# A change to a kernel

A Trainium2 kernel in raw Bass. Each change is traced through the code before it is run; then its result is given, and at the end why.

## The inputs

From the reference program:

~~~python
kernel_name = 'mk_macaron_d1_jaxref_r8_368061'
_drawn_inputs = setup_inputs
def setup_inputs(seed: int=0):
    np.random.seed(seed)
    _w = jnp.asarray
    def _L0_attn_setup():
        import jax, jax.numpy as jnp
        import numpy as np
        B, T, D = (8, 512, 128)
        def log_g(x):
            return jnp.where(x >= 0, jnp.log(jnp.maximum(x, 0) + 0.5), -jax.nn.softplus(-x))
        key = jax.random.key(seed)
        kx, kf, ki, kh = jax.random.split(key, 4)
        s = 1.0 / np.sqrt(D).astype(np.float32)
        return {'x': jax.random.normal(kx, (B, T, D), dtype=jnp.float32), 'Wf': jax.random.normal(kf, (D, D), dtype=jnp.float32) * s, 'Wi': jax.random.normal(ki, (D, D), dtype=jnp.float32) * s, 'Wh': jax.random.normal(kh, (D, D), dtype=jnp.float32) * s}
    _L0_attn_in = _L0_attn_setup()
    def _L0_ffn_setup():
        import jax, jax.numpy as jnp
        import numpy as np
        EPS = 1e-08
        def _ternary_linear(x, w):
            alpha = jnp.mean(jnp.abs(w))
            w_t = jnp.sign(w) * (jnp.abs(w) > 0.5 * alpha).astype(w.dtype)
            w_q = w + jax.lax.stop_gradient(w_t - w)
            d = x.shape[-1]
            rms = jnp.sqrt(jnp.sum(x * x, axis=-1, keepdims=True)) / jnp.sqrt(jnp.asarray(d, x.dtype))
            x_norm = x / (rms + EPS)
            return jnp.einsum('bsd,fd->bsf', x_norm, w_q)
        key = jax.random.key(seed)
        k1, k2, k3 = jax.random.split(key, 3)
        d_model, d_ff = (128, 512)
        B, S = (4, 512)
        x = jax.random.normal(k1, (B, S, d_model), dtype=jnp.float32)
        w_up = jax.random.normal(k2, (d_ff, d_model), dtype=jnp.float32) * 0.02
        w_down = jax.random.normal(k3, (d_model, d_ff), dtype=jnp.float32) * 0.02
        return {'x': x, 'w_up': w_up, 'w_down': w_down}
    _L0_ffn_in = _L0_ffn_setup()
    _d = {'L0_attn_x': _L0_attn_in['x'], 'L0_attn_Wf': _L0_attn_in['Wf'], 'L0_attn_Wi': _L0_attn_in['Wi'], 'L0_attn_Wh': _L0_attn_in['Wh'], 'L0_ffn_w_up': _L0_ffn_in['w_up'], 'L0_ffn_w_down': _L0_ffn_in['w_down']}
    _x0 = _d['L0_attn_x']
    _d['L0_attn_x'] = jax.random.normal(jax.random.fold_in(jax.random.key(seed), 1), (32, 256, 128), dtype=_x0.dtype)
    del _x0
    return _d
def setup_inputs(seed=0):
    import zlib
    import numpy as np
    out = dict(_drawn_inputs(seed))
    spreads = {}
    factors = {}
    for name, (base, spread) in spreads.items():
        noise = np.random.default_rng([zlib.crc32(name.encode()), seed]).standard_normal(out[name].shape)
        drawn = base * np.exp(spread * noise) if base else spread * noise
        out[name] = jnp.asarray(drawn.astype(out[name].dtype))
    for name, factor in factors.items():
        out[name] = (out[name] * factor).astype(out[name].dtype)
    return out
~~~

## The kernel

This version passes the check below.

~~~python
from contextlib import ExitStack
import concourse.bass as bass
from concourse import mybir
F32 = mybir.dt.float32
F16 = mybir.dt.float16
BF16 = mybir.dt.bfloat16
ALU = mybir.AluOpType
ACT = mybir.ActivationFunctionType
AXIS = mybir.AxisListType
P = 128
TILES = 4
GT = TILES * P
LN_EPS = 1e-5
RMS_EPS = 1e-8
H_SPLIT = 0.5
XN_SPLIT = 4096.0
POOL_TILES = 2
HALF = P // 2
OFF_DIAGONAL = -float(2 ** 60)
def build_macaron(nc, x_in, w_f, w_i, w_h, w_up, w_down, x_out):
    batch, seq, d = x_in.shape
    dff = w_up.shape[0]
    chunks = dff // P
    tiles = batch * seq // P
    groups = tiles // TILES
    assert d == P and chunks == 4 and GT % seq == 0 and groups % 2 == 0
    x_src = x_in.rearrange("b s d -> (b s) d").rearrange("(n p) d -> p n d", p=P)
    x_dst = x_out.rearrange("b s d -> (b s) d").rearrange("(n p) d -> p n d", p=P)
    with ExitStack() as ctx:
        def sb(name, shape, dt=F32):
            return ctx.enter_context(nc.sbuf_tensor(name, shape, dt))
        def sem(name):
            return ctx.enter_context(nc.semaphore(name))
        X = sb("X", [P, tiles, d])
        ident = sb("ident", [P, P])
        ident16 = sb("ident16", [P, P], BF16)
        off_diag = sb("off_diag", [P, TILES, HALF], BF16)
        ones = sb("ones", [P, P])
        half = sb("half", [P, 4 * TILES])
        minus_half = sb("minus_half", [P, TILES])
        up_raw = sb("up_raw", [P, chunks, d])
        down_raw = sb("down_raw", [P, dff])
        gate_raw = sb("gate_raw", [P, 3, d])
        below = sb("below", [P, dff])
        up_t = sb("up_t", [P, dff])
        down_t = sb("down_t", [P, dff])
        abs_sum = sb("abs_sum", [P, 2])
        limit = sb("limit", [P, 4])
        up_w = sb("up_w", [P, dff], F16)
        down_w = sb("down_w", [P, chunks, d], F16)
        down_w_half = sb("down_w_half", [P, chunks, d], F16)
        gate_w = sb("gate_w", [P, 3, d])
        st = sb("st", [P, 3, 2, TILES, 6])
        mv = [sb(f"mv{l}", [P, tiles, 3]) for l in range(3)]
        neg_mean = [sb(f"neg_mean{l}", [P, tiles]) for l in range(3)]
        shift = sb("shift", [P, tiles])
        rstd = [sb(f"rstd{l}", [P, tiles]) for l in range(3)]
        var_eps = sb("var_eps", [P, 2, TILES])
        root = [sb(f"root{l}", [P, 2, 2 * TILES, 2]) for l in range(3)]
        den = [sb(f"den{l}", [P, 2, 2 * TILES]) for l in range(3)]
        xn = sb("xn", [P, 2, TILES, d])
        xt_hi = sb("xt_hi", [P, 2, GT], F16)
        xt_lo = sb("xt_lo", [P, 2, GT], F16)
        h_hi = sb("h_hi", [P, 2, chunks, GT], F16)
        h_lo = sb("h_lo", [P, 2, chunks, GT], F16)
        square_junk = sb("square_junk", [P, 2, TILES, P], BF16)
        ssq = sb("ssq", [P, 2, TILES])
        rms = sb("rms", [P, 2, TILES])
        rms_den = sb("rms_den", [P, 4, TILES])
        y_scale = sb("y_scale", [P, 2, TILES])
        xt = sb("xt", [P, 2, GT])
        sig_h = sb("sig_h", [P, 2, GT])
        sig_i = sb("sig_i", [P, 2, GT])
        cand = sb("cand", [P, 2, GT])
        inject = sb("inject", [P, 2, GT])
        hidden = sb("hidden", [P, 2, GT])
        T = ctx.enter_context(nc.psum_tensor("T", [P, GT], F32))
        G = ctx.enter_context(nc.psum_tensor("G", [P, TILES, P], F32))
        U01 = ctx.enter_context(nc.psum_tensor("U01", [P, 2, GT], F32))
        U23 = ctx.enter_context(nc.psum_tensor("U23", [P, 2, GT], F32))
        Y = ctx.enter_context(nc.psum_tensor("Y", [P, 2, TILES, d], F32))
        U = [U01, U23]
        Z = [[U01[:, 0, :], U01[:, 1, :], U23[:, 0, :]],
             [U23[:, 1, :], Y[:, 0].rearrange("p t d -> p (t d)"), Y[:, 1].rearrange("p t d -> p (t d)")]]
        O = G
        x_loaded = [sem(f"x_loaded{g}") for g in range(groups)]
        x_stored = sem("x_stored")
        w_up_loaded, w_down_loaded, w_gate_loaded = sem("w_up_loaded"), sem("w_down_loaded"), sem("w_gate_loaded")
        consts_set, ident_zero = sem("consts_set"), sem("ident_zero")
        wsum_done, wtotal_done, limit_done = sem("wsum_done"), sem("wtotal_done"), sem("limit_done")
        mask_done = sem("mask_done")
        below_done, ternary_done = sem("below_done"), sem("ternary_done")
        w_turned, w_taken = sem("w_turned"), sem("w_taken")
        stats_done = [sem(f"stats_done{l}") for l in range(3)]
        mv_done = [sem(f"mv_done{l}") for l in range(3)]
        var_set = [sem(f"var_set{l}") for l in range(3)]
        root_done = [sem(f"root_done{l}") for l in range(3)]
        den_done = [sem(f"den_done{l}") for l in range(3)]
        rstd_done = [sem(f"rstd_done{l}") for l in range(3)]
        shift_done, xn_act_ready = sem("shift_done"), sem("xn_act_ready")
        xn_ready, xt_ready, xt_taken, hi_ready = sem("xn_ready"), sem("xt_ready"), sem("xt_taken"), sem("hi_ready")
        up_ready, gelu_done = sem("up_ready"), sem("gelu_done")
        h_hi_done, h_lo_done, w_halved = sem("h_hi_done"), sem("h_lo_done"), sem("w_halved")
        gram_done, ssq_done, rms_ready = sem("gram_done"), sem("ssq_done"), sem("rms_ready")
        rms_den_done, y_scale_done = sem("rms_den_done"), sem("y_scale_done")
        down_done, ffn_added = sem("down_done"), sem("ffn_added")
        gate_ready, sig_done, cand_done = sem("gate_ready"), sem("sig_done"), sem("cand_done")
        inject_done, scan_done = sem("inject_done"), sem("scan_done")
        turned_back, rnn_added = sem("turned_back"), sem("rnn_added")
        block = ctx.enter_context(nc.Block())
        def cols(g, n=TILES):
            return slice(g * TILES, g * TILES + n)
        def links(l):
            singles = 4 if l == 0 else groups
            return [(l, g, 1) for g in range(singles)] + [(l, g, 2) for g in range(singles, groups, 2)]
        def link_of(l, g):
            return next(i for i, (_, first, n) in enumerate(links(l)) if first <= g < first + n)
        def by_both(n):
            return groups + 2 <= n < 2 * groups
        def of_ffn(F):
            return F % groups
        @block.sync
        def _(sp):
            for g in range(groups):
                if g == 2:
                    sp.wait_ge(w_up_loaded, 16)
                    sp.wait_ge(w_down_loaded, 16)
                sp.dma_start(X[:, cols(g), :], x_src[:, cols(g), :]).then_inc(x_loaded[g], 16)
            for g in range(groups):
                sp.wait_ge(ffn_added, groups + g + 1)
                sp.dma_start(x_dst[:, cols(g), :], X[:, cols(g), :]).then_inc(x_stored, 16)
            sp.wait_ge(x_stored, 16 * groups)
        @block.gpsimd
        def _(pool):
            eng = nc.gpsimd
            eng.memset(ident[:], 0.0).then_inc(ident_zero, 1)
            eng.memset(ones[:], 1.0).then_inc(consts_set, 1)
            eng.memset(half[:], 0.5).then_inc(consts_set, 1)
            eng.memset(minus_half[:], -0.5).then_inc(consts_set, 1)
            pool.wait_ge(ident_zero, 1)
            eng.affine_select(out=ident[:], in_=ident[:], compare_op=ALU.not_equal, fill=1.0, base=0,
                              pattern=[[-1, P]], channel_multiplier=1).then_inc(consts_set, 1)
            def gram_constants():
                eng.memset(ident16[:], 0.0).then_inc(ident_zero, 1)
                eng.memset(off_diag[:], OFF_DIAGONAL).then_inc(ident_zero, 1)
                pool.wait_ge(ident_zero, 3)
                eng.affine_select(out=ident16[:], in_=ident16[:], compare_op=ALU.not_equal, fill=1.0, base=0,
                                  pattern=[[-1, P]], channel_multiplier=1).then_inc(consts_set, 1)
                for n in range(2):
                    eng.affine_select(out=off_diag[:], in_=off_diag[:], compare_op=ALU.not_equal, fill=0.0, base=-n * HALF,
                                      pattern=[[0, TILES], [-1, HALF]], channel_multiplier=1).then_inc(mask_done, 1)
                    pool.wait_ge(mask_done, n + 1)
            def ln_roots(i, l, first, n):
                w, par = n * TILES, i % 2
                pool.wait_ge(mv_done[l], i + 1)
                eng.tensor_scalar(mv[l][:, cols(first, w), 2], mv[l][:, cols(first, w), 1], RMS_EPS ** 2, LN_EPS * RMS_EPS ** 2,
                                  ALU.mult, ALU.add).then_inc(var_set[l], 1)
                eng.tensor_scalar(neg_mean[l][:, cols(first, w)], mv[l][:, cols(first, w), 0], -1.0, 1.0,
                                  ALU.mult, ALU.mult).then_inc(var_set[l], 1)
                pool.wait_ge(var_set[l], 2 * (i + 1))
                eng.tensor_tensor(root[l][:, par, 0:w, :], mv[l][:, cols(first, w), 1:3], half[:, 0:2 * w].rearrange("p (t e) -> p t e", e=2),
                                  ALU.pow).then_inc(root_done[l], 1)
                pool.wait_ge(root_done[l], i + 1)
                eng.tensor_tensor(den[l][:, par, 0:w], root[l][:, par, 0:w, 0], root[l][:, par, 0:w, 1],
                                  ALU.add).then_inc(den_done[l], 1)
            def rnn_scales(g):
                pool.wait_ge(var_set[1], 2 * (g + 1))
                eng.tensor_tensor(rstd[1][:, cols(g)], var_eps[:, g % 2, :], minus_half[:],
                                  ALU.pow).then_inc(rstd_done[1], 1)
                pool.wait_ge(rstd_done[1], g + 1)
                eng.tensor_tensor(shift[:, cols(g)], neg_mean[1][:, cols(g)], rstd[1][:, cols(g)],
                                  ALU.mult).then_inc(shift_done, 1)
            def norm(n):
                l, g = divmod(n, groups)
                pool.wait_ge(rstd_done[l], link_of(l, g) + 1)
                if n >= 2:
                    pool.wait_ge(xt_ready, n - 1)
                for t in range(POOL_TILES if by_both(n) else TILES):
                    c = g * TILES + t
                    m = eng.tensor_scalar(xn[:, n % 2, t, :], X[:, c, :], neg_mean[l][:, c:c + 1], rstd[l][:, c:c + 1],
                                          ALU.add, ALU.mult)
                m.then_inc(xn_ready, 1)
            def rms_step(F):
                par = F % 2
                pool.wait_ge(ssq_done, F + 1)
                eng.tensor_tensor(rms[:, par, :], ssq[:, par, :], half[:, 0:TILES], ALU.pow).then_inc(rms_ready, 1)
                pool.wait_ge(rms_ready, F + 1)
                eng.tensor_scalar(rms_den[:, F % 4, :], rms[:, par, :], 2.0 / dff ** 0.5, 2.0 * H_SPLIT * RMS_EPS,
                                  ALU.mult, ALU.add).then_inc(rms_den_done, 1)
            def inject_step(g):
                pool.wait_ge(cand_done, g + 1)
                pool.wait_ge(sig_done, 3 * g + 2)
                if g >= 2:
                    pool.wait_ge(scan_done, g - 1)
                eng.tensor_tensor(inject[:, g % 2, :], sig_i[:, g % 2, :], cand[:, g % 2, :], ALU.mult).then_inc(inject_done, 1)
            gram_constants()
            ln_roots(0, *links(0)[0])
            norm(0)
            ln_roots(1, *links(0)[1])
            norm(1)
            ln_roots(2, *links(0)[2])
            for s in range(0, 3 * groups):
                k, r, q = s, s - groups, s - 2 * groups
                if 0 <= k - 2 < groups:
                    rms_step(k - 2)
                if 0 <= q - 2 < groups:
                    rms_step(q - 2 + groups)
                if s + 2 < 3 * groups:
                    norm(s + 2)
                if 0 <= r < groups:
                    inject_step(r)
                if 0 <= s - 12 < groups:
                    rnn_scales(s - 12)
                if k == 0:
                    ln_roots(3, *links(0)[3])
                if k + 4 < groups and k % 2 == 1:
                    ln_roots(link_of(0, k + 3), *links(0)[link_of(0, k + 3)])
                if 0 <= s - 28 < groups:
                    ln_roots(link_of(2, s - 28), *links(2)[link_of(2, s - 28)])
            rms_step(2 * groups - 2)
            rms_step(2 * groups - 1)
        @block.scalar
        def _(act):
            eng = nc.scalar
            eng.dma_start(up_raw[:], w_up.rearrange("(c p) d -> p c d", p=P)).then_inc(w_up_loaded, 16)
            eng.dma_start(down_raw[:], w_down).then_inc(w_down_loaded, 16)
            for n, w in enumerate((w_h, w_i, w_f)):
                eng.dma_start(gate_raw[:, n, :], w).then_inc(w_gate_loaded, 16)
            act.preload_act_table(ACT.Gelu)
            def high_part(F):
                n = F if F < groups else F + groups
                act.wait_ge(xt_ready, n + 1)
                if F >= 2:
                    act.wait_ge(up_ready, 2 * F - 2)
                eng.mul(xt_hi[:, F % 2, :], T[:], XN_SPLIT).then_inc(hi_ready, 1)
            def rnn_moments(g):
                act.wait_ge(mv_done[1], g + 1)
                if g >= 2:
                    act.wait_ge(rstd_done[1], g - 1)
                eng.activation(var_eps[:, g % 2, :], mv[1][:, cols(g), 1], ACT.Copy, bias=LN_EPS).then_inc(var_set[1], 1)
                eng.mul(neg_mean[1][:, cols(g)], mv[1][:, cols(g), 0], -1.0).then_inc(var_set[1], 1)
            def norm_tile(n, t):
                g = n - groups
                act.wait_ge(shift_done, g + 1)
                act.wait_ge(xt_ready, n - 1)
                c = g * TILES + t
                eng.activation(xn[:, n % 2, t, :], X[:, c, :], ACT.Identity, bias=shift[:, c:c + 1],
                               scale=rstd[1][:, c:c + 1]).then_inc(xn_act_ready, 1)
            def gelu(F, part):
                act.wait_ge(up_ready, 2 * F + part + 1)
                eng.activation(U[part][:], U[part][:], ACT.Gelu, scale=1.0 / XN_SPLIT).then_inc(gelu_done, 1)
            def h_high(F, part):
                act.wait_ge(gelu_done, 2 * F + part + 1)
                if F >= 2:
                    act.wait_ge(down_done, F - 1)
                eng.mul(h_hi[:, F % 2, 2 * part:2 * part + 2, :], U[part][:], H_SPLIT).then_inc(h_hi_done, 1)
            def copy_turned(g):
                act.wait_ge(xt_ready, groups + g + 1)
                if g >= 2:
                    act.wait_ge(gate_ready, 3 * (g - 1))
                eng.copy(xt[:, g % 2, :], T[:]).then_inc(xt_taken, 1)
            def gate(g, n):
                act.wait_ge(gate_ready, 3 * g + n + 1)
                if n == 1 and g >= 2:
                    act.wait_ge(inject_done, g - 1)
                out = (sig_h[:, g % 2, :], sig_i[:, g % 2, :], Z[g % 2][2])[n]
                eng.activation(out, Z[g % 2][n], ACT.Sigmoid).then_inc(sig_done, 1)
            def turned(n):
                if groups <= n < 2 * groups:
                    copy_turned(n - groups)
                elif n < 3 * groups:
                    high_part(n if n < groups else n - groups)
            def sum_squares(F):
                act.wait_ge(gram_done, F + 1)
                if F >= 2:
                    act.wait_ge(rms_ready, F - 1)
                for t in range(TILES):
                    m = eng.activation(square_junk[:, F % 2, t, 0:HALF], G[:, t, 0:HALF], ACT.Relu, accum_out=ssq[:, F % 2, t:t + 1])
                m.then_inc(ssq_done, 1)
            def ffn(F, n_next):
                gelu(F, 0)
                turned(n_next)
                h_high(F, 0)
                gelu(F, 1)
                h_high(F, 1)
                if F not in (0, groups):
                    sum_squares(F - 1)
            act.wait_ge(w_turned, 1)
            eng.copy(up_w[:], Y[:, 0].rearrange("p t d -> p (t d)")).then_inc(w_taken, 1)
            high_part(0)
            act.wait_ge(w_turned, 2)
            eng.copy(gate_w[:], G[:, 0:3, :]).then_inc(w_taken, 1)
            for k in range(groups):
                if k == 1:
                    act.wait_ge(w_turned, 3)
                    eng.copy(down_w[:], Y[:, 1]).then_inc(w_taken, 1)
                ffn(k, k + 1)
                if k >= 11:
                    rnn_moments(k - 11)
            act.preload_act_table(ACT.Sigmoid)
            for r in range(groups):
                turned(groups + r + 1)
                if by_both(groups + r + 2):
                    norm_tile(groups + r + 2, 2)
                gate(r, 0)
                gate(r, 1)
                if by_both(groups + r + 2):
                    norm_tile(groups + r + 2, 3)
                gate(r, 2)
                if r == 0:
                    sum_squares(groups - 1)
                if r + 5 < groups:
                    rnn_moments(r + 5)
            act.preload_act_table(ACT.Gelu)
            for k in range(groups):
                ffn(groups + k, 2 * groups + k + 1)
            sum_squares(2 * groups - 1)
        @block.tensor
        def _(pe):
            pe.wait_ge(consts_set, 4)
            pe.wait_ge(wsum_done, 2)
            pe.matmul(G[:, 0, 0:2], ones[:], abs_sum[:], start=True, stop=True).then_inc(wtotal_done, 1)
            pe.wait_ge(ternary_done, 1)
            for c in range(chunks):
                m = pe.transpose(Y[:, 0, c, :], up_t[:, c * P:(c + 1) * P], ident[:])
            m.then_inc(w_turned, 1)
            def turn(n):
                pe.wait_ge(xn_ready, n + 1)
                if by_both(n):
                    pe.wait_ge(xn_act_ready, 2 * (n - groups - 1))
                if n >= 1:
                    pe.wait_ge(xt_taken, n)
                for t in range(TILES):
                    m = pe.transpose(T[:, t * P:(t + 1) * P], xn[:, n % 2, t, :], ident[:])
                m.then_inc(xt_ready, 1)
            def up(F, part):
                n = F if F < groups else F + groups
                if part == 0:
                    pe.wait_ge(xt_taken, n + 1)
                if F == 0:
                    pe.wait_ge(w_taken, 1)
                elif F == groups:
                    pe.wait_ge(sig_done, 3 * groups - 4 + 2 * part)
                    pe.wait_ge(cand_done, groups - 1 + part)
                    if part == 1:
                        pe.wait_ge(scan_done, groups - 1)
                else:
                    pe.wait_ge(h_lo_done, 2 * F + part - 1)
                for c in range(2):
                    f0 = (2 * part + c) * P
                    pe.matmul(U[part][:, c, :], up_w[:, f0:f0 + P], xt_hi[:, F % 2, :], start=True, stop=False)
                    m = pe.matmul(U[part][:, c, :], up_w[:, f0:f0 + P], xt_lo[:, F % 2, :], start=False, stop=True)
                m.then_inc(up_ready, 1)
            def gram(F):
                par = F % 2
                pe.wait_ge(h_lo_done, 2 * F + 2)
                if F == 0:
                    pe.wait_ge(consts_set, 5)
                    pe.wait_ge(mask_done, 2)
                    pe.wait_ge(w_taken, 2)
                elif F == groups:
                    pe.wait_ge(rnn_added, groups)
                if F >= 1:
                    pe.wait_ge(ssq_done, F)
                for n in range(2):
                    pe.matmul(G[n * HALF:(n + 1) * HALF, :, 0:HALF], ident16[:, n * HALF:(n + 1) * HALF], off_diag[:],
                              start=True, stop=False, tile_position=(0, n * HALF))
                for t in range(TILES):
                    for c in range(chunks):
                        last = t == TILES - 1 and c == chunks - 1
                        for right in (h_hi, h_lo):
                            for n in range(2):
                                i = slice(t * P + n * HALF, t * P + (n + 1) * HALF)
                                m = pe.matmul(G[n * HALF:(n + 1) * HALF, t, 0:HALF], h_hi[:, par, c, i], right[:, par, c, i],
                                              start=False, stop=last and right is h_lo, tile_position=(0, n * HALF))
                m.then_inc(gram_done, 1)
            def down(F):
                par = F % 2
                if F == 0:
                    pe.wait_ge(w_halved, 1)
                if F >= 2:
                    pe.wait_ge(ffn_added, F - 1)
                for t in range(TILES):
                    for c in range(chunks):
                        for part, w in ((h_hi, down_w), (h_lo, down_w_half)):
                            m = pe.matmul(Y[:, par, t, :], part[:, par, c, t * P:(t + 1) * P], w[:, c, :],
                                          start=(c == 0 and part is h_hi), stop=(c == chunks - 1 and part is h_lo))
                m.then_inc(down_done, 1)
            def gates(g):
                pe.wait_ge(xt_taken, groups + g + 1)
                if g >= 2:
                    pe.wait_ge(cand_done, g - 1)
                    pe.wait_ge(sig_done, 3 * (g - 1))
                    pe.wait_ge(scan_done, g - 1)
                elif g == 0:
                    pe.wait_ge(h_lo_done, 2 * groups)
                for n in range(3):
                    if g == 1 and n >= 1:
                        pe.wait_ge(ffn_added, groups - 2 + n)
                    pe.matmul(Z[g % 2][n], gate_w[:, n, :], xt[:, g % 2, :], start=True, stop=True).then_inc(gate_ready, 1)
            def turn_back(g):
                pe.wait_ge(scan_done, g + 1)
                if g == 0:
                    pe.wait_ge(ssq_done, groups)
                else:
                    pe.wait_ge(rnn_added, g)
                for t in range(TILES):
                    m = pe.transpose(O[:, t, :], hidden[:, g % 2, t * P:(t + 1) * P], ident[:])
                m.then_inc(turned_back, 1)
            turn(0)
            pe.wait_ge(w_gate_loaded, 48)
            pe.wait_ge(limit_done, 1)
            for n in range(3):
                m = pe.transpose(G[:, n, :], gate_raw[:, n, :], ident[:])
            m.then_inc(w_turned, 1)
            up(0, 0)
            turn(1)
            up(0, 1)
            pe.wait_ge(ternary_done, 2)
            for c in range(chunks):
                m = pe.transpose(Y[:, 1, c, :], down_t[:, c * P:(c + 1) * P], ident[:])
            m.then_inc(w_turned, 1)
            for k in range(1, groups):
                up(k, 0)
                turn(k + 1)
                up(k, 1)
                gram(k - 1)
                down(k - 1)
            for r in range(groups):
                turn(groups + r + 1)
                gates(r)
                if r >= 1:
                    turn_back(r - 1)
                if r == 0:
                    gram(groups - 1)
                    down(groups - 1)
            up(groups, 0)
            turn(2 * groups + 1)
            up(groups, 1)
            turn_back(groups - 1)
            for k in range(1, groups):
                up(groups + k, 0)
                if k + 1 < groups:
                    turn(2 * groups + k + 1)
                up(groups + k, 1)
                gram(groups + k - 1)
                down(groups + k - 1)
            gram(2 * groups - 1)
            down(2 * groups - 1)
        @block.vector
        def _(dve):
            vec = nc.vector
            def weight_sum(n):
                dve.wait_ge((w_up_loaded, w_down_loaded)[n], 16)
                vec.tensor_reduce(abs_sum[:, n:n + 1], down_raw[:] if n else up_raw[:].rearrange("p c d -> p (c d)"),
                                  AXIS.X, ALU.add, apply_absolute_value=True).then_inc(wsum_done, 1)
            def weight_limits():
                dve.wait_ge(wtotal_done, 1)
                for n in range(2):
                    for sign in range(2):
                        m = vec.tensor_scalar(limit[:, 2 * n + sign:2 * n + sign + 1], G[:, 0, n:n + 1],
                                              (0.5 if sign == 0 else -0.5) / (dff * d), None, ALU.mult)
                m.then_inc(limit_done, 1)
                dve.wait_ge(limit_done, 1)
            def ternary_below(n, raw):
                if n:
                    dve.wait_ge(ternary_done, n)
                vec.tensor_scalar(below[:], raw, limit[:, 2 * n + 1:2 * n + 2], None, ALU.is_lt).then_inc(below_done, 1)
            def ternary(n, raw, out):
                dve.wait_ge(below_done, n + 1)
                vec.scalar_tensor_tensor(out=out[:], in0=raw, scalar=limit[:, 2 * n:2 * n + 1], in1=below[:],
                                         op0=ALU.is_gt, op1=ALU.subtract).then_inc(ternary_done, 1)
            def stats(l, g):
                dve.wait_ge(x_loaded[g], 16)
                for t in range(TILES):
                    m = vec.bn_stats(st[:, l, g % 2, t, :], X[:, g * TILES + t, :])
                m.then_inc(stats_done[l], 1)
            def mean_var(l, g):
                dve.wait_ge(stats_done[l], g + 1)
                for t in range(TILES):
                    m = vec.bn_aggr(mv[l][:, g * TILES + t, 0:2], st[:, l, g % 2, t, :])
                _, first, n = links(l)[link_of(l, g)]
                if g == first + n - 1:
                    m.then_inc(mv_done[l], 1)
            def scales(i, l, first, n):
                dve.wait_ge(den_done[l], i + 1)
                vec.reciprocal(rstd[l][:, cols(first, n * TILES)], den[l][:, i % 2, 0:n * TILES]).then_inc(rstd_done[l], 1)
            def low_part(F):
                dve.wait_ge(hi_ready, F + 1)
                vec.scalar_tensor_tensor(out=xt_lo[:, F % 2, :], in0=T[:], scalar=XN_SPLIT, in1=xt_hi[:, F % 2, :],
                                         op0=ALU.mult, op1=ALU.subtract).then_inc(xt_taken, 1)
            def h_low(F, part):
                dve.wait_ge(h_hi_done, 2 * F + part + 1)
                vec.scalar_tensor_tensor(out=h_lo[:, F % 2, 2 * part:2 * part + 2, :], in0=h_hi[:, F % 2, 2 * part:2 * part + 2, :],
                                         scalar=-1.0 / H_SPLIT, in1=U[part][:], op0=ALU.mult, op1=ALU.add).then_inc(h_lo_done, 1)
            def halve_down():
                dve.wait_ge(w_taken, 3)
                vec.tensor_scalar(down_w_half[:], down_w[:], H_SPLIT, None, ALU.mult).then_inc(w_halved, 1)
            def scale_y(F):
                dve.wait_ge(rms_den_done, F + 1)
                vec.reciprocal(y_scale[:, F % 2, :], rms_den[:, F % 4, :]).then_inc(y_scale_done, 1)
            def add_ffn(F):
                dve.wait_ge(y_scale_done, F + 1)
                dve.wait_ge(down_done, F + 1)
                for t in range(TILES):
                    xt_ = X[:, of_ffn(F) * TILES + t, :]
                    m = vec.scalar_tensor_tensor(out=xt_, in0=Y[:, F % 2, t, :], scalar=y_scale[:, F % 2, t:t + 1], in1=xt_,
                                                 op0=ALU.mult, op1=ALU.add)
                m.then_inc(ffn_added, 1)
            def candidate(g):
                dve.wait_ge(sig_done, 3 * g + 1)
                if g >= 2:
                    dve.wait_ge(inject_done, g - 1)
                vec.scalar_tensor_tensor(out=cand[:, g % 2, :], in0=Z[g % 2][0], scalar=0.5, in1=sig_h[:, g % 2, :],
                                         op0=ALU.add, op1=ALU.max).then_inc(cand_done, 1)
            def scan(g):
                dve.wait_ge(inject_done, g + 1)
                dve.wait_ge(sig_done, 3 * g + 3)
                if g >= 2:
                    dve.wait_ge(turned_back, g - 1)
                for b in range(GT // seq):
                    part = slice(b * seq, (b + 1) * seq)
                    m = vec.tensor_tensor_scan(hidden[:, g % 2, part], Z[g % 2][2][:, part], inject[:, g % 2, part],
                                               0.5, ALU.mult, ALU.add)
                m.then_inc(scan_done, 1)
            def add_rnn(g):
                dve.wait_ge(turned_back, g + 1)
                vec.tensor_tensor(X[:, cols(g), :], O[:], X[:, cols(g), :], ALU.add).then_inc(rnn_added, 1)
            later = [(l, g, t) for l in (1, 2) for g in range(groups) for t in range(TILES)]
            def later_stats(s):
                room = 0 if s < groups - 9 else 1 if s < groups - 5 else 4
                for _ in range(min(room, len(later))):
                    l, g, t = later.pop(0)
                    if t == 0:
                        dve.wait_ge(ffn_added if l == 1 else rnn_added, g + 1)
                    m = vec.bn_stats(st[:, l, g % 2, t, :], X[:, g * TILES + t, :])
                    if t == TILES - 1:
                        m.then_inc(stats_done[l], 1)
                        mean_var(l, g)
            def finish_ffn(k, q):
                for j, E in ((k - 2, k - 2), (q - 2, groups + q - 2)):
                    if 0 <= j < groups:
                        scale_y(E)
                        add_ffn(E)
            stats(0, 0)
            mean_var(0, 0)
            weight_sum(0)
            weight_sum(1)
            weight_limits()
            ternary_below(0, up_raw[:].rearrange("p c d -> p (c d)"))
            scales(0, *links(0)[0])
            ternary(0, up_raw[:].rearrange("p c d -> p (c d)"), up_t)
            stats(0, 1)
            mean_var(0, 1)
            stats(0, 2)
            mean_var(0, 2)
            low_part(0)
            scales(1, *links(0)[1])
            ternary_below(1, down_raw[:])
            ternary(1, down_raw[:], down_t)
            stats(0, 3)
            mean_var(0, 3)
            scales(2, *links(0)[2])
            for s in range(0, 3 * groups + 2):
                k, r, q = s, s - groups, s - 2 * groups
                F = k if k < groups else groups + q
                in_ffn = 0 <= k < groups or 0 <= q < groups
                if k + 4 < groups:
                    stats(0, k + 4)
                    mean_var(0, k + 4)
                if k + 3 < groups and k >= 2 and k % 2 == 0:
                    scales(link_of(0, k + 2), *links(0)[link_of(0, k + 2)])
                if s > 2 * groups and 0 <= s - 29 < groups:
                    scales(s - 29, *links(2)[s - 29])
                if 0 <= r - 1 < groups:
                    scan(r - 1)
                if not in_ffn:
                    finish_ffn(k, q)
                if 0 <= r < groups:
                    candidate(r)
                if 29 <= s <= 2 * groups:
                    scales(s - 29, *links(2)[s - 29])
                if r == groups - 1:
                    low_part(groups)
                if in_ffn:
                    if F + 1 not in (groups, 2 * groups):
                        low_part(F + 1)
                    if F == 1:
                        halve_down()
                    h_low(F, 0)
                    h_low(F, 1)
                    finish_ffn(k, q)
                later_stats(s)
                if 0 <= r - 1 < groups:
                    add_rnn(r - 1)
                if k == 0:
                    scales(3, *links(0)[3])
def kernel(**inputs):
    import numpy as np
    import concourse.bacc as bacc
    from concourse.bass_utils import run_bass_kernel_spmd as run
    names = ["L0_attn_x", "L0_attn_Wf", "L0_attn_Wi", "L0_attn_Wh", "L0_ffn_w_up", "L0_ffn_w_down"]
    nc = bacc.Bacc("TRN2", target_bir_lowering=False, num_devices=1)
    arrays, args = {}, []
    for name in names:
        a = np.ascontiguousarray(inputs[name])
        arrays[f"in_{name}"] = a
        args.append(nc.dram_tensor(f"in_{name}", a.shape, mybir.dt.from_np(a.dtype), kind="ExternalInput").ap())
    out = nc.dram_tensor("out_x", arrays["in_L0_attn_x"].shape, F32, kind="ExternalOutput").ap()
    build_macaron(nc, *args, out)
    return run(nc, [arrays], core_ids=[0]).results[0]["out_x"]
~~~

## The check

Each version is built for the chip and then run in the instruction-level simulator with its race detector on. The run must end, and the outputs must be finite and agree with the reference within bounds. A version can fail by a data race, a semaphore race, a deadlock, NaN or inf, wrong values, a read of memory that it has not written, or a refusal by the build. The simulator fills memory that was never written with NaN and refuses most reads of bytes that still belong to an earlier tile.

## Change 1, to the kernel above

~~~diff
--- before.py
+++ after.py
@@ -42,8 +42,7 @@
         down_raw = sb("down_raw", [P, dff])
         gate_raw = sb("gate_raw", [P, 3, d])
         below = sb("below", [P, dff])
-        up_t = sb("up_t", [P, dff])
-        down_t = sb("down_t", [P, dff])
+        abs_junk = sb("abs_junk", [P, 2, dff])
         abs_sum = sb("abs_sum", [P, 2])
         limit = sb("limit", [P, 4])
         up_w = sb("up_w", [P, dff], F16)
@@ -90,7 +89,7 @@
         wsum_done, wtotal_done, limit_done = sem("wsum_done"), sem("wtotal_done"), sem("limit_done")
         mask_done = sem("mask_done")
         below_done, ternary_done = sem("below_done"), sem("ternary_done")
-        w_turned, w_taken = sem("w_turned"), sem("w_taken")
+        w_turned, gate_taken, xn_first = sem("w_turned"), sem("gate_taken"), sem("xn_first")
         stats_done = [sem(f"stats_done{l}") for l in range(3)]
         mv_done = [sem(f"mv_done{l}") for l in range(3)]
         var_set = [sem(f"var_set{l}") for l in range(3)]
@@ -122,10 +121,13 @@
         @block.sync
         def _(sp):
             for g in range(groups):
-                if g == 2:
-                    sp.wait_ge(w_up_loaded, 16)
-                    sp.wait_ge(w_down_loaded, 16)
                 sp.dma_start(X[:, cols(g), :], x_src[:, cols(g), :]).then_inc(x_loaded[g], 16)
+                if g == 0:
+                    sp.dma_start(up_raw[:], w_up.rearrange("(c p) d -> p c d", p=P)).then_inc(w_up_loaded, 16)
+                if g == 1:
+                    sp.dma_start(down_raw[:], w_down).then_inc(w_down_loaded, 16)
+                    for n, w in enumerate((w_h, w_i, w_f)):
+                        sp.dma_start(gate_raw[:, n, :], w).then_inc(w_gate_loaded, 16)
             for g in range(groups):
                 sp.wait_ge(ffn_added, groups + g + 1)
                 sp.dma_start(x_dst[:, cols(g), :], X[:, cols(g), :]).then_inc(x_stored, 16)
@@ -157,12 +159,16 @@
                                   ALU.mult, ALU.add).then_inc(var_set[l], 1)
                 eng.tensor_scalar(neg_mean[l][:, cols(first, w)], mv[l][:, cols(first, w), 0], -1.0, 1.0,
                                   ALU.mult, ALU.mult).then_inc(var_set[l], 1)
-                pool.wait_ge(var_set[l], 2 * (i + 1))
+                pool.wait_ge(var_set[l], 2 * i + 1 if l == 0 else 2 * (i + 1))
                 eng.tensor_tensor(root[l][:, par, 0:w, :], mv[l][:, cols(first, w), 1:3], half[:, 0:2 * w].rearrange("p (t e) -> p t e", e=2),
                                   ALU.pow).then_inc(root_done[l], 1)
                 pool.wait_ge(root_done[l], i + 1)
                 eng.tensor_tensor(den[l][:, par, 0:w], root[l][:, par, 0:w, 0], root[l][:, par, 0:w, 1],
                                   ALU.add).then_inc(den_done[l], 1)
+            def first_roots():
+                pool.wait_ge(var_set[0], 1)
+                eng.tensor_tensor(root[0][:, 0, 0:TILES, :], mv[0][:, cols(0), 1:3], half[:, 0:2 * TILES].rearrange("p (t e) -> p t e", e=2),
+                                  ALU.pow).then_inc(root_done[0], 1)
             def rnn_scales(g):
                 pool.wait_ge(var_set[1], 2 * (g + 1))
                 eng.tensor_tensor(rstd[1][:, cols(g)], var_eps[:, g % 2, :], minus_half[:],
@@ -194,8 +200,7 @@
                     pool.wait_ge(scan_done, g - 1)
                 eng.tensor_tensor(inject[:, g % 2, :], sig_i[:, g % 2, :], cand[:, g % 2, :], ALU.mult).then_inc(inject_done, 1)
             gram_constants()
-            ln_roots(0, *links(0)[0])
-            norm(0)
+            first_roots()
             ln_roots(1, *links(0)[1])
             norm(1)
             ln_roots(2, *links(0)[2])
@@ -222,11 +227,11 @@
         @block.scalar
         def _(act):
             eng = nc.scalar
-            eng.dma_start(up_raw[:], w_up.rearrange("(c p) d -> p c d", p=P)).then_inc(w_up_loaded, 16)
-            eng.dma_start(down_raw[:], w_down).then_inc(w_down_loaded, 16)
-            for n, w in enumerate((w_h, w_i, w_f)):
-                eng.dma_start(gate_raw[:, n, :], w).then_inc(w_gate_loaded, 16)
             act.preload_act_table(ACT.Gelu)
+            def weight_sum(n):
+                act.wait_ge((w_up_loaded, w_down_loaded)[n], 16)
+                eng.activation(abs_junk[:, n, :], down_raw[:] if n else up_raw[:].rearrange("p c d -> p (c d)"), ACT.Abs,
+                               accum_out=abs_sum[:, n:n + 1]).then_inc(wsum_done, 1)
             def high_part(F):
                 n = F if F < groups else F + groups
                 act.wait_ge(xt_ready, n + 1)
@@ -279,21 +284,21 @@
                 m.then_inc(ssq_done, 1)
             def ffn(F, n_next):
                 gelu(F, 0)
-                turned(n_next)
+                if F > 0:
+                    turned(n_next)
                 h_high(F, 0)
                 gelu(F, 1)
+                if F == 0:
+                    turned(n_next)
                 h_high(F, 1)
                 if F not in (0, groups):
                     sum_squares(F - 1)
-            act.wait_ge(w_turned, 1)
-            eng.copy(up_w[:], Y[:, 0].rearrange("p t d -> p (t d)")).then_inc(w_taken, 1)
+            weight_sum(0)
+            weight_sum(1)
             high_part(0)
-            act.wait_ge(w_turned, 2)
-            eng.copy(gate_w[:], G[:, 0:3, :]).then_inc(w_taken, 1)
+            act.wait_ge(w_turned, 3)
+            eng.copy(gate_w[:], G[:, 0:3, :]).then_inc(gate_taken, 1)
             for k in range(groups):
-                if k == 1:
-                    act.wait_ge(w_turned, 3)
-                    eng.copy(down_w[:], Y[:, 1]).then_inc(w_taken, 1)
                 ffn(k, k + 1)
                 if k >= 11:
                     rnn_moments(k - 11)
@@ -317,19 +322,19 @@
             sum_squares(2 * groups - 1)
         @block.tensor
         def _(pe):
-            pe.wait_ge(consts_set, 4)
-            pe.wait_ge(wsum_done, 2)
-            pe.matmul(G[:, 0, 0:2], ones[:], abs_sum[:], start=True, stop=True).then_inc(wtotal_done, 1)
-            pe.wait_ge(ternary_done, 1)
-            for c in range(chunks):
-                m = pe.transpose(Y[:, 0, c, :], up_t[:, c * P:(c + 1) * P], ident[:])
-            m.then_inc(w_turned, 1)
+            def weight_total(n):
+                pe.wait_ge(wsum_done, n + 1)
+                pe.matmul(G[:, 0, n:n + 1], ones[:], abs_sum[:, n:n + 1], start=True, stop=True).then_inc(wtotal_done, 1)
+            def turn_first():
+                for t in range(TILES):
+                    pe.wait_ge(xn_first, t + 1)
+                    m = pe.transpose(T[:, t * P:(t + 1) * P], xn[:, 0, t, :], ident[:])
+                m.then_inc(xt_ready, 1)
             def turn(n):
-                pe.wait_ge(xn_ready, n + 1)
+                pe.wait_ge(xn_ready, n)
                 if by_both(n):
                     pe.wait_ge(xn_act_ready, 2 * (n - groups - 1))
-                if n >= 1:
-                    pe.wait_ge(xt_taken, n)
+                pe.wait_ge(xt_taken, n)
                 for t in range(TILES):
                     m = pe.transpose(T[:, t * P:(t + 1) * P], xn[:, n % 2, t, :], ident[:])
                 m.then_inc(xt_ready, 1)
@@ -338,7 +343,7 @@
                 if part == 0:
                     pe.wait_ge(xt_taken, n + 1)
                 if F == 0:
-                    pe.wait_ge(w_taken, 1)
+                    pe.wait_ge(ternary_done, 1)
                 elif F == groups:
                     pe.wait_ge(sig_done, 3 * groups - 4 + 2 * part)
                     pe.wait_ge(cand_done, groups - 1 + part)
@@ -357,7 +362,7 @@
                 if F == 0:
                     pe.wait_ge(consts_set, 5)
                     pe.wait_ge(mask_done, 2)
-                    pe.wait_ge(w_taken, 2)
+                    pe.wait_ge(gate_taken, 1)
                 elif F == groups:
                     pe.wait_ge(rnn_added, groups)
                 if F >= 1:
@@ -407,19 +412,26 @@
                 for t in range(TILES):
                     m = pe.transpose(O[:, t, :], hidden[:, g % 2, t * P:(t + 1) * P], ident[:])
                 m.then_inc(turned_back, 1)
-            turn(0)
+            pe.wait_ge(consts_set, 4)
+            pe.wait_ge(w_up_loaded, 16)
+            for c in range(chunks):
+                m = pe.transpose(Y[:, 0, c, :], up_raw[:, c, :], ident[:])
+            m.then_inc(w_turned, 1)
+            weight_total(0)
+            pe.wait_ge(w_down_loaded, 16)
+            for c in range(chunks):
+                m = pe.transpose(Y[:, 1, c, :], down_raw[:, c * P:(c + 1) * P], ident[:])
+            m.then_inc(w_turned, 1)
+            weight_total(1)
+            turn_first()
             pe.wait_ge(w_gate_loaded, 48)
-            pe.wait_ge(limit_done, 1)
+            pe.wait_ge(limit_done, 2)
             for n in range(3):
                 m = pe.transpose(G[:, n, :], gate_raw[:, n, :], ident[:])
             m.then_inc(w_turned, 1)
             up(0, 0)
+            up(0, 1)
             turn(1)
-            up(0, 1)
-            pe.wait_ge(ternary_done, 2)
-            for c in range(chunks):
-                m = pe.transpose(Y[:, 1, c, :], down_t[:, c * P:(c + 1) * P], ident[:])
-            m.then_inc(w_turned, 1)
             for k in range(1, groups):
                 up(k, 0)
                 turn(k + 1)
@@ -450,26 +462,24 @@
         @block.vector
         def _(dve):
             vec = nc.vector
-            def weight_sum(n):
-                dve.wait_ge((w_up_loaded, w_down_loaded)[n], 16)
-                vec.tensor_reduce(abs_sum[:, n:n + 1], down_raw[:] if n else up_raw[:].rearrange("p c d -> p (c d)"),
-                                  AXIS.X, ALU.add, apply_absolute_value=True).then_inc(wsum_done, 1)
-            def weight_limits():
-                dve.wait_ge(wtotal_done, 1)
-                for n in range(2):
-                    for sign in range(2):
-                        m = vec.tensor_scalar(limit[:, 2 * n + sign:2 * n + sign + 1], G[:, 0, n:n + 1],
-                                              (0.5 if sign == 0 else -0.5) / (dff * d), None, ALU.mult)
+            def weight_limits(n):
+                dve.wait_ge(wtotal_done, n + 1)
+                for sign in range(2):
+                    m = vec.tensor_scalar(limit[:, 2 * n + sign:2 * n + sign + 1], G[:, 0, n:n + 1],
+                                          (0.5 if sign == 0 else -0.5) / (dff * d), None, ALU.mult)
                 m.then_inc(limit_done, 1)
-                dve.wait_ge(limit_done, 1)
-            def ternary_below(n, raw):
+            def ternary_below(n):
+                dve.wait_ge(w_turned, n + 1)
+                dve.wait_ge(limit_done, n + 1)
                 if n:
                     dve.wait_ge(ternary_done, n)
-                vec.tensor_scalar(below[:], raw, limit[:, 2 * n + 1:2 * n + 2], None, ALU.is_lt).then_inc(below_done, 1)
-            def ternary(n, raw, out):
+                vec.tensor_scalar(below[:], Y[:, n].rearrange("p t d -> p (t d)"), limit[:, 2 * n + 1:2 * n + 2], None,
+                                  ALU.is_lt).then_inc(below_done, 1)
+            def ternary(n):
                 dve.wait_ge(below_done, n + 1)
-                vec.scalar_tensor_tensor(out=out[:], in0=raw, scalar=limit[:, 2 * n:2 * n + 1], in1=below[:],
-                                         op0=ALU.is_gt, op1=ALU.subtract).then_inc(ternary_done, 1)
+                out = down_w[:].rearrange("p c d -> p (c d)") if n else up_w[:]
+                vec.scalar_tensor_tensor(out=out, in0=Y[:, n].rearrange("p t d -> p (t d)"), scalar=limit[:, 2 * n:2 * n + 1],
+                                         in1=below[:], op0=ALU.is_gt, op1=ALU.subtract).then_inc(ternary_done, 1)
             def stats(l, g):
                 dve.wait_ge(x_loaded[g], 16)
                 for t in range(TILES):
@@ -485,6 +495,19 @@
             def scales(i, l, first, n):
                 dve.wait_ge(den_done[l], i + 1)
                 vec.reciprocal(rstd[l][:, cols(first, n * TILES)], den[l][:, i % 2, 0:n * TILES]).then_inc(rstd_done[l], 1)
+            def first_variances():
+                dve.wait_ge(mv_done[0], 1)
+                vec.tensor_scalar(mv[0][:, cols(0), 2], mv[0][:, cols(0), 1], RMS_EPS ** 2, LN_EPS * RMS_EPS ** 2,
+                                  ALU.mult, ALU.add).then_inc(var_set[0], 1)
+            def first_norm():
+                dve.wait_ge(root_done[0], 1)
+                vec.tensor_tensor(den[0][:, 0, 0:TILES], root[0][:, 0, 0:TILES, 0], root[0][:, 0, 0:TILES, 1],
+                                  ALU.add).then_inc(den_done[0], 1)
+                scales(0, *links(0)[0])
+                dve.wait_ge(rstd_done[0], 1)
+                for t in range(TILES):
+                    vec.tensor_scalar(xn[:, 0, t, :], X[:, t, :], mv[0][:, t, 0:1], rstd[0][:, t:t + 1],
+                                      ALU.subtract, ALU.mult).then_inc(xn_first, 1)
             def low_part(F):
                 dve.wait_ge(hi_ready, F + 1)
                 vec.scalar_tensor_tensor(out=xt_lo[:, F % 2, :], in0=T[:], scalar=XN_SPLIT, in1=xt_hi[:, F % 2, :],
@@ -494,7 +517,7 @@
                 vec.scalar_tensor_tensor(out=h_lo[:, F % 2, 2 * part:2 * part + 2, :], in0=h_hi[:, F % 2, 2 * part:2 * part + 2, :],
                                          scalar=-1.0 / H_SPLIT, in1=U[part][:], op0=ALU.mult, op1=ALU.add).then_inc(h_lo_done, 1)
             def halve_down():
-                dve.wait_ge(w_taken, 3)
+                dve.wait_ge(ternary_done, 2)
                 vec.tensor_scalar(down_w_half[:], down_w[:], H_SPLIT, None, ALU.mult).then_inc(w_halved, 1)
             def scale_y(F):
                 dve.wait_ge(rms_den_done, F + 1)
@@ -544,27 +567,31 @@
                         add_ffn(E)
             stats(0, 0)
             mean_var(0, 0)
-            weight_sum(0)
-            weight_sum(1)
-            weight_limits()
-            ternary_below(0, up_raw[:].rearrange("p c d -> p (c d)"))
-            scales(0, *links(0)[0])
-            ternary(0, up_raw[:].rearrange("p c d -> p (c d)"), up_t)
+            first_variances()
             stats(0, 1)
             mean_var(0, 1)
+            weight_limits(0)
+            weight_limits(1)
+            first_norm()
+            ternary_below(0)
+            ternary(0)
+            low_part(0)
+            scales(1, *links(0)[1])
+            ternary_below(1)
+            ternary(1)
+            halve_down()
             stats(0, 2)
             mean_var(0, 2)
-            low_part(0)
-            scales(1, *links(0)[1])
-            ternary_below(1, down_raw[:])
-            ternary(1, down_raw[:], down_t)
             stats(0, 3)
             mean_var(0, 3)
-            scales(2, *links(0)[2])
             for s in range(0, 3 * groups + 2):
                 k, r, q = s, s - groups, s - 2 * groups
                 F = k if k < groups else groups + q
                 in_ffn = 0 <= k < groups or 0 <= q < groups
+                if k == 0:
+                    h_low(0, 0)
+                    scales(2, *links(0)[2])
+                    low_part(1)
                 if k + 4 < groups:
                     stats(0, k + 4)
                     mean_var(0, k + 4)
@@ -583,11 +610,10 @@
                 if r == groups - 1:
                     low_part(groups)
                 if in_ffn:
-                    if F + 1 not in (groups, 2 * groups):
+                    if F + 1 not in (1, groups, 2 * groups):
                         low_part(F + 1)
-                    if F == 1:
-                        halve_down()
-                    h_low(F, 0)
+                    if F > 0:
+                        h_low(F, 0)
                     h_low(F, 1)
                     finish_ffn(k, q)
                 later_stats(s)
~~~

### Trace

1. The diff in order; x is (32, 256, 128), so tiles = 64 and groups = 16.
- Buffers: `up_t` and `down_t` go (2 KiB per partition each), `abs_junk` comes (4 KiB). SBUF does not grow.
- Semaphores: `w_taken` goes; `gate_taken` and `xn_first` come.
- Sync: all weight loads move to this queue, in the order x0, up, x1, down, gates, x2 and on.
- Pool: the wait in `ln_roots` becomes `2 * i + 1` for l = 0; `first_roots` replaces `ln_roots(0)`, and `norm(0)` goes.
- Scalar: weight sums by `ACT.Abs` with `accum_out`; `turned(1)` moves behind `gelu(0, 1)`; the up_w and down_w copies go.
- Tensor: raw weights are transposed into Y; `weight_total(n)` writes one G column each; `turn_first` is new; `turn(n)` waits on `xn_ready` n.
- Vector: limits per weight; ternary reads Y and writes `up_w`/`down_w`; `first_variances` and `first_norm` are new; the first part of the loop is reordered.

2. Loads. Does anything still need the removed waits before x2? They only paced the queue. Readers of the weights wait on `w_up_loaded` 16, `w_down_loaded` 16 and `w_gate_loaded` 48. The last is the full sum of three DMAs, so partial completion cannot meet it. This closes.

3. `var_set[0]` now has two incrementing engines. `first_variances` (DVE) gives 1. Pool's `first_roots` waits `pool.wait_ge(var_set[0], 1)` before any Pool instruction increments it. Pool's `ln_roots(1)` then adds 2 and waits for 2*1+1 = 3; `ln_roots(2)` waits for 5. DVE increments it only once, before everything else, so each threshold names one set of increments. `neg_mean[0]` for group 0 is never written, but `norm(1)` starts at column 4 and `first_norm` takes `mv[0][:, t, 0:1]` with subtract. This closes.

4. `root_done[0]`: `first_roots` gives 1, `ln_roots(1)` gives 2, both on Pool, and Pool's `ln_roots(1)` waits for 2. Could a later root satisfy `dve.wait_ge(root_done[0], 1)` early? Both come from Pool, and its eight cores are not a barrier to each other. The GPSIMD page of the Trainium skill says that a core may start the next instruction while others finish the last. However, the root of link 1 is issued only after `var_set[0]` reaches 3, and the increment to 2 belongs to that later instruction on the same strict queue. An instruction's completion needs all eight cores, each of which goes through its instructions in order, so the first completion precedes the second. This closes.

5. `den_done[0]` also has two incrementing engines now. The DVE lines are:
`vec.tensor_tensor(den[0][:, 0, 0:TILES], ... ALU.add).then_inc(den_done[0], 1)`
followed by `scales(0, *links(0)[0])`, which does `dve.wait_ge(den_done[l], i + 1)`, that is 1, and then reads `den[0][:, 0, 0:4]`.
Pool's `ln_roots(1)` ends in `eng.tensor_tensor(den[l][:, par, 0:w], ...).then_inc(den_done[l], 1)` with par = 1. Does anything hold this Pool increment until after the DVE one?

6. Pool's conditions up to that increment are `mv_done[0]` >= 2, `var_set[0]` >= 3 and `root_done[0]` >= 2. The first comes from DVE's `mean_var(0, 1)`, which stands before `weight_limits(0)`, `weight_limits(1)` and `first_norm()` in the DVE program. The others come from Pool itself and from `first_variances`. Nothing there depends on `first_norm`. In the other direction, DVE needs only `root_done[0]` >= 1. The two increments are unordered.

7. Values: DVE stops in `weight_limits(1)` until `wtotal_done` 2, which needs the down load, a 512-element ACT sum and a matmul. Meanwhile Pool may complete link 1's denominator, so `den_done[0]` = 1 by Pool alone. DVE then issues its add, and the wait for 1 is already met. The reciprocal may read `den[0][:, 0]` without a completed add behind it. The Vector engine page says that the DRAIN does not make a same-engine read-after-write safe, so queue order does not repair this. If DVE's increment comes first instead, the same threshold of 1 is met by another increment. The wait is ambiguous on every schedule. `scales(1)` waits for 2, which needs both and is sound.

8. G at the start: `weight_total(1)` writes `G[:, 0, 1:2]` after `wsum_done` 2. `weight_limits(0)` reads `G[:, 0, 0:1]` after `wtotal_done` 1. Is the PE write ordered with that DVE read? PE waits for neither `limit_done` 1 nor any later DVE result there. The bytes differ, but the bank and quadrants are the same. The PSUM page calls two engines on one bank and quadrant at once a collision even at other columns. DVE reaches this read after `mean_var(0, 1)`, PE its write after down has landed and been summed. Overlap is possible and depends on timing. The second `start=True` clears bits, not data, so column 0's value survives.

9. Y and ternary: `ternary_below(n)` waits `w_turned` n+1 and `limit_done` n+1, and `ternary` waits `below_done`. One tensor input is in PSUM, the other and the scalar in SBUF, which is legal. Outputs are fp16 values -1, 0, 1 in SBUF. `below` is reused after `ternary_done` 1. `down(0)` writes Y[:, 0] after `w_halved` 1, itself behind `ternary_done` 2. This closes.

10. xn and T: `turn_first` waits `xn_first` 1..4, incremented only by DVE. `turn(1)` waits `xn_ready` 1 from `norm(1)` and `xt_taken` 1; `turn(17)` waits `xn_ready` 17, and `norm(1)` to `norm(17)` give 17. `norm(2)` writes slot 0 after `xt_ready` 1. Pool's `ln_roots(2)` reuses root slot 0 after `rstd_done[0]` 2, which is behind DVE's `scales(1)`, whose threshold of 2 includes DVE's own add. This closes.

11. Progress: the ACT sums feed the PE totals, then the DVE limits, `first_norm`, `turn_first`, `high_part(0)`, `low_part(0)` and `up(0, 0)`. PE's gate transposes wait `limit_done` 2, already reached. `low_part(1)` needs `hi_ready` 2: ACT does `gelu(0,0)`, `h_high(0,0)`, `gelu(0,1)`, then `turned(1)`, while PE does both `up(0, ...)` before `turn(1)`. `scales(2)` waits for `den_done[0]` 3 after Pool's `norm(1)`, which needs only `rstd_done[0]` 2. No cycle appears.

12. Weighing: the ambiguous wait on `den_done[0]` >= 1 is certain on every schedule, because Pool's and DVE's increments are unordered. Its consequence in memory, an unordered read of den, depends on which comes first. The G bank overlap comes earlier in program order but touches disjoint bytes and depends on timing; it is the main reason a data race could be named instead. The forecast is a semaphore race on `den_done[0]` at `scales(0)`.

Verdict before the run: it fails with a semaphore race (chance of passing: 6 in 100).

### Result

The version failed with a data race.

~~~text
PsumBankConflict: PSUM bank conflict (core 0): PE WRITE(G) and the earlier DVE READ(G) both use PSUM bank 1, partitions 0-31, and nothing orders them: the earlier instruction is DVE instruction #19 and engine PE is only synchronized with DVE instructions through #0.
Prior Instruction I-5869 : DVE TensorScalarPtr out=[dt.float32@limit_set+1:[[4, 128], [1, 1]]] in=[dt.float32@G_set:[[512, 128], [1, 1]], -0.00000762939453125] op0=AluOpType.mult reverse0=False op1=AluOpType.bypass reverse1=False apply_transpose=False is_tensor_scalar_addr=False is_scalar_tensor_tensor=False is_tensor_tensor_scan=False negate_second_output=False  update:S[limit_done]++1
Current Instruction I-1739 :  PE Matmult wait:S[wsum_done]>=2 out=[dt.float32@G_set+1:[[512, 128], [1, 1]]] in=[dt.float32@abs_sum_set+1:[[2, 128], [1, 1]], dt.float32@ones_set:[[128, 128], [1, 128]]] start_tensor_calc=True stop_tensor_calc=True tile_size=(128, 128) tile_position=(0, 0)  update:S[wtotal_done]++1
~~~

## Trying a fix

Step 8 found this: PE's write is `weight_total(1)` into `G_set+1`, waiting only `wsum_done` >= 2; DVE instruction #19 is `weight_limits(0)`'s last read, updating `limit_done`. PE must wait for `limit_done` 1. The unordered `den_done[0]` increments of steps 5 to 7 are mended too.

~~~diff
--- before.py
+++ after.py
@@ -164,4 +164,6 @@
                                   ALU.pow).then_inc(root_done[l], 1)
                 pool.wait_ge(root_done[l], i + 1)
+                if l == 0 and i == 1:
+                    pool.wait_ge(rstd_done[0], 1)
                 eng.tensor_tensor(den[l][:, par, 0:w], root[l][:, par, 0:w, 0], root[l][:, par, 0:w, 1],
                                   ALU.add).then_inc(den_done[l], 1)
@@ -325,4 +327,6 @@
             def weight_total(n):
                 pe.wait_ge(wsum_done, n + 1)
+                if n:
+                    pe.wait_ge(limit_done, n)
                 pe.matmul(G[:, 0, n:n + 1], ones[:], abs_sum[:, n:n + 1], start=True, stop=True).then_inc(wtotal_done, 1)
             def turn_first():
~~~

`limit_done` 1 follows both reads of column 0, so PE's second write is ordered. `rstd_done[0]` 1 follows DVE's wait on `den_done[0]`, so Pool's increment cannot meet it. Neither wait closes a cycle: `weight_limits(0)` needs only `wtotal_done` 1, and `first_norm` only `root_done[0]` 1. The remaining risk is a fault hidden later, perhaps around the consecutive Pool increments of `root_done[0]` or the reordered first group. Chance of passing: 85 in 100.

The patched version passed the check.

The run confirms that the two waits together pass; it tested neither alone, and the patched version was not run on a chip. The G wait cures the conflict. "`first_norm` only `root_done[0]` 1" omits its waits on `den_done[0]` and `rstd_done[0]`, both met by DVE's own increments.

## Why change 1 failed

Two engines on one PSUM bank and the same 32-partition quadrant need an order even at disjoint columns. The rule comes from the bank, not from the bytes. The passing kernel had one matmul write both columns before any read, and the next PE write of G waited for `limit_done`.

A chip could be harmed too: such an overlap is a collision that can return wrong data, though whether it occurs depends on timing.

The trace in hindsight. Step 8 found the exact pair, bank and missing wait. Step 12 went wrong: it set the pair aside because it "touches disjoint bytes and depends on timing" and ranked `den_done[0]` first. The check needs only the same bank and partitions and no ordering, and it files a bank conflict as a data race.

The order was also printed. `scales(0)` is inside `first_norm()`, which stands behind `weight_limits(1)`, and that waits for `wtotal_done` 2, the increment of the very matmul that conflicts. So the ambiguous wait cannot be reached before that matmul runs. "Certain on every schedule" did not make it first.

The `den_done[0]` fault of steps 5 to 7 holds by the code: Pool's increment was ordered neither after DVE's wait for 1 nor after the increment that this wait counts. The patched version puts it after that wait, through `rstd_done[0]`. No run reported this fault. Step 3's closure of `var_set[0]` holds by the code.

To carry over. When one PSUM result is split into two matmuls that a second engine reads in turn, check that the later matmul waits for the earlier read or uses another bank or other quadrants, since disjoint columns do not separate them. When two faults are found, follow the waits to see which one must be reached first.
